# A change to a kernel

A Trainium2 kernel in raw Bass. Each change is traced through the code before it is run; then its result is given, and at the end why.

## The inputs

From the reference program:

~~~python
kernel_name = 'mk_metaformer_d2_conv_nchw384_r4_8709e0'
~~~

The reference program's inputs, by name, type and shape:

~~~text
x: float32 [4, 96, 56, 56]
L0_conv_w_v: float32 [96, 1, 3, 3]
L0_conv_b_v: float32 [96]
L0_conv_w_q: float32 [96, 1, 3, 3]
L0_conv_b_q: float32 [96]
L0_conv_w_k: float32 [96, 1, 3, 3]
L0_conv_b_k: float32 [96]
L0_conv_w_off1: float32 [96, 1, 3, 3]
L0_conv_b_off1: float32 [96]
L0_conv_ln_g: float32 [96]
L0_conv_ln_b: float32 [96]
L0_conv_w_off2: float32 [2, 96]
L0_conv_w_out: float32 [96, 96]
L0_ffn_gate_w: float32 [96, 4]
L0_ffn_gate_b: float32 [4]
L0_ffn_w1: float32 [4, 96, 384]
L0_ffn_b1: float32 [4, 384]
L0_ffn_w2: float32 [4, 384, 96]
L0_ffn_b2: float32 [4, 96]
L1_conv_w77: float32 [96, 1, 7, 7]
L1_conv_b77: float32 [96]
L1_conv_w53: float32 [96, 1, 5, 3]
L1_conv_b53: float32 [96]
L1_conv_w35: float32 [96, 1, 3, 5]
L1_conv_b35: float32 [96]
L1_conv_w7w: float32 [96, 1, 1, 7]
L1_conv_w7h: float32 [96, 1, 7, 1]
L1_conv_w5w: float32 [96, 1, 1, 5]
L1_conv_w5h: float32 [96, 1, 5, 1]
L1_ffn_gate_w: float32 [96, 4]
L1_ffn_gate_b: float32 [4]
L1_ffn_w1: float32 [4, 96, 384]
L1_ffn_b1: float32 [4, 384]
L1_ffn_w2: float32 [4, 384, 96]
L1_ffn_b2: float32 [4, 96]
~~~

## The kernel

This version passes the check below. Parts that the changes do not touch are left out, as marked.

~~~python
import math
from collections import namedtuple
from contextlib import ExitStack
import concourse.bass as bass
from concourse import mybir
F32 = mybir.dt.float32
F32R = mybir.dt.float32r
I32 = mybir.dt.int32
U32 = mybir.dt.uint32
ALU = mybir.AluOpType
ACT = mybir.ActivationFunctionType
AX_X = mybir.AxisListType.X
NB, C, SIDE = 4, 96, 56
PIX = SIDE * SIDE
KSIDE = SIDE // 2
POINTS = KSIDE * KSIDE
E, HID = 4, 384
SCALE = 32 ** -0.5
SUB = 2 * SIDE
NSUB = 4
TILE = NSUB * SUB
TILES = PIX // TILE
SUBS = TILES * NSUB
CHUNKS = E * HID // 128
CPE = HID // 128
G = 3
Q = 4
QPIX = PIX // Q
QROWS = SIDE // Q
QPTS = POINTS // Q
HPTS = QPTS // 2
GQ = 2 * Q
VBLK = QPIX // SUB
YCOL = QPIX // 2
PAD_A, PAD_C = 1, 3
ROWS_A = QROWS + 2 * PAD_A
CG = 6
CGROUPS = C // CG
# ... lines 39 to 41 left out
K_IN, K_OUT = CG * BAND, CG * QROWS
XCOLS = BANDS * SIDE
T_OWN, T_PIX, T_ATT = 4, 5, 7
FILLS = CGROUPS // 2
FILL_STEP, FILL_CHUNK, FILL_PITCH, FILL_MM = 4, 2, 7, 3
LN_C_EPS, LN_T_EPS, TOPK_EPS = 1e-6, 1e-5, 1e-9
LN_EPS = {"c": LN_C_EPS, "f": LN_T_EPS}
PARTS = 4
HID_RING, H_BANKS, Y_BANKS = 4, 2, 2
# ... lines 51 to 55 left out
ATTN_SLOT = {2: 0, 3: 2}
# ... lines 57 to 69 stand in the diff
for _slot, _p in STEPS:
# ... lines 71 to 86 left out
for _i, _step in enumerate(STEPS):
# ... lines 88 to 94 stand in the diff
    return slot if slot >= 0 else None
# ... lines 96 to 112 left out
def metaformer_kernel(nc, a, out):
    with ExitStack() as ctx:
        def sb(name, shape, dt=F32):
            return ctx.enter_context(nc.sbuf_tensor(name, shape, dt))
        def bank(name):
            return ctx.enter_context(nc.psum_tensor(name, [128, 512], F32))
        def sem(name):
            return ctx.enter_context(nc.semaphore(name))
# ... lines 121 to 137 left out
        ident = sb("ident", [128, 128])
# ... lines 139 to 142 left out
        w1h = [sb(f"w1h{l}", [C, E * HID], F32R) for l in range(2)]
        w1l = [sb(f"w1l{l}", [C, E * HID], F32R) for l in range(2)]
        w2 = [sb(f"w2_{l}", [128, CHUNKS, C]) for l in range(2)]
# ... lines 146 to 167 left out
        w_a, b_a, w_c, w53, w35, w7, w5, b_c = views(all_w)
        toep_own = sb("toep_own", [128, T_OWN * 7 * K_OUT])
# ... lines 170 to 179 left out
        ln_cm = [sb(f"ln_cm{i}", [C, TILE]) for i in range(2)]
        xh = sb("xh", [C, XRING * TILE], F32R)
# ... lines 182 to 190 stand in the diff
                  toep_own[0:C, 0:E * HID]]
        SE = E * SUBS
# ... lines 193 to 202 left out
        xq = x_mem[:, 0:G * ROWS_A * SIDE].rearrange("p (g n) -> p g n", g=G)
        xt = x_mem[0:K_IN, :].rearrange("p (r g x) -> p r g x", g=CGROUPS, r=BANDS)
        vq_mem = sb("vq_mem", [128, 2 * G * QPIX])
        value = vq_mem[:, 0:G * QPIX].rearrange("p (g n) -> p g n", g=G)
        query = vq_mem[:, G * QPIX:2 * G * QPIX].rearrange("p (g n) -> p g n", g=G)
        kon_mem = sb("kon_mem", [128, 2 * G * QPTS + 4 * 2 * G * 128])
        key = kon_mem[:, 0:G * QPTS].rearrange("p (g n) -> p g n", g=G)
        off = kon_mem[:, G * QPTS:2 * G * QPTS].rearrange("p (g n) -> p g n", g=G)
        off_t = kon_mem[0:HPTS, 2 * G * QPTS:2 * G * QPTS + 2 * G * 128].rearrange("p (h n) -> p h n", h=2)
# ... lines 212 to 234 left out
        res_mem = sb("res_mem", [128, CGROUPS * XCOLS])
        x_res = res_mem[0:C, 0:PIX]
        acc = [m[0:K_OUT, 0:CGROUPS * XCOLS].rearrange("p (g n) -> p g n", g=CGROUPS) for m in (vq_mem, res_mem)]
# ... lines 238 to 243 stand in the diff
                    return part_t[:, (g - g0) * 7 + dx].rearrange("p c r -> p (c r)")
        h_ps = [bank(f"h_ps{i}") for i in range(H_BANKS)]
# ... lines 246 to 248 left out
        score_ps = lg_ps[0:SUB, 0:SE].rearrange("p (e s) -> p e s", e=E)
# ... lines 250 to 255 stand in the diff
        w1_split = sem("w1_split")
# ... lines 257 to 283 left out
        y_used = sem("y_used")
        gate_ld = [sem(f"gate_ld{i}") for i in range(2)]
        res_ld = sem("res_ld")
        summed = sem("summed")
# ... lines 288 to 293 left out
        gates_st = [[sem(f"gates_st{u}_{i}") for i in range(2)] for u in range(SLOTS)]
# ... lines 295 to 300 stand in the diff
        o_var = sem("o_var")
# ... lines 302 to 309 left out
        attn_st = [sem(f"attn_st{q}") for q in range(Q)]
# ... lines 311 to 320 stand in the diff
        at_order = [("attn", 0), ("attn", 1), ("attn", 2), ("gen", 0), ("conv", 0), ("attn", 3), ("gen", 1),
                    ("conv", 1), ("conv", 2), ("conv", 3)]
# ... lines 323 to 332 stand in the diff
        LEAD_APPLY, LEAD_BACK, LEAD_MOVE, LEAD_SCORES, LEAD_LATE_MOVE = (3, 9), 8, 9, 10, 4
# ... lines 334 to 336 left out
        XQ_LOADS = [sum(Q + (image in DIRECT) for image in range(b + 1)) for b in range(NB)]
# ... lines 338 to 357 left out
        def tile_cols(m):
            return slice(m * TILE, (m + 1) * TILE)
        def spare(b, i):
            return 2 if b == 0 or b == 1 and i < AT_KEY else 0
        def at_bank(b, i):
            return (at_ps, *y_ps)[i % 3] if spare(b, i) else at_ps
# ... lines 364 to 372 left out
        def _(sp):
# ... lines 374 to 384 left out
            def const(dst, src):
                sp.dma_start(dst, src).then_inc(const_ld, 16)
                const_count[0] += 1
            def load_constants():
# ... lines 389 to 400 stand in the diff
                        sp.dma_start(dst, src).then_inc(taps_ld, 16)
# ... lines 402 to 423 left out
            def store_norm(job):
                if job.kind == "c":
# ... lines 426 to 438 left out
                    sp.dma_start(dst, src).then_inc(norm_st[k, b, job.n % 2], 16)
            def load_quarter(b, q):
# ... lines 441 to 447 stand in the diff
                for i in range(2):
                    sp.wait_ge(norm_st["a", b, i], norm_stores(("a", b), i, TILES - 1 if split else QUARTER_TILES[q]))
                for r0, r1 in ((0, LAST_ROW), (ROWS_A - PAD_A, ROWS_A)) if split else ((0, ROWS_A),):
                    sp.dma_start(xq[q::Q, :, r0 * SIDE:r1 * SIDE], norm["a"][b].rearrange("(g c) n -> c g n", g=G)[
# ... lines 452 to 458 stand in the diff
                        sp.wait_ge(at_free, AT["conv", b - 1] + FILLS)
                for i in range(2):
                    sp.wait_ge(norm_st["c", b, i], norm_stores(("c", b), i, BAND_TILES[r]))
                sp.dma_start(x_mem[0:K_IN, r * CGROUPS * SIDE:(r + 1) * CGROUPS * SIDE],
                             norm["c"][b].rearrange("y (c g) x -> (y c) (g x)", c=CG)[
                                 r * QROWS * CG:(r * QROWS + BAND) * CG]).then_inc(xt_ld, 16)
            def load_gates(u, m, i):
# ... lines 466 to 473 stand in the diff
                sp.dma_start(res[:, :], ffn_src[u][:, tile_cols(m)]).then_inc(res_ld, 16)
            def store_ffn(u, m):
                sp.wait_ge(summed, 3 * (TILES * u + m + 1))
# ... lines 477 to 501 left out
            def load_taps():
                sp.wait_ge(wc_done, 1)
                with nc.allow_non_contiguous_dma("small"):
# ... lines 505 to 515 left out
# ... lines 516 to 522 stand in the diff
            def store_attn(b, q):
                sp.wait_ge(at_free, AT["attn", b] + AT_Y + 2 * (q + 1))
# ... lines 525 to 530 left out
            for (slot, p), after in zip(STEPS, STEPS[1:] + [None]):
# ... lines 532 to 544 left out
# ... lines 545 to 554 stand in the diff
                    load_quarter(0, 2)
# ... lines 556 to 559 left out
                if p == 2 and conv is not None:
                    load_band(conv, 0)
# ... lines 562 to 569 stand in the diff
                    if b == 1:
# ... lines 571 to 576 stand in the diff
                if 6 in stages:
# ... lines 578 to 598 left out
                if (slot, p) == (-1, 1):
                    with nc.allow_non_contiguous_dma("small"):
                        sp.dma_start(ref_pos[:, :], a["c_ref_pos"]).then_inc(w_out_ld, 16)
                        sp.dma_start(ln_gb[:, 0], a["L0_conv_ln_g"].partition_broadcast(HPTS)).then_inc(w_out_ld, 16)
                        sp.dma_start(ln_gb[:, 1], a["L0_conv_ln_b"].partition_broadcast(HPTS)).then_inc(w_out_ld, 16)
                        sp.dma_start(w_off2[:, :], a["L0_conv_w_off2"].partition_broadcast(HPTS)).then_inc(w_out_ld, 16)
                    sp.dma_start(w_out[:, :], a["L0_conv_w_out"]).then_inc(w_out_ld, 16)
# ... lines 606 to 615 stand in the diff
                    if p < TILES - 1:
                        load_gates(u, p + 1, 1)
# ... lines 618 to 623 stand in the diff
# ... lines 624 to 627 left out
        def _(act):
# ... lines 629 to 644 left out
            def move(job):
# ... lines 646 to 655 left out
                if job.kind == "f":
                    tau = f_count(job)
                    if tau >= XRING:
# ... lines 659 to 673 stand in the diff
# ... lines 674 to 684 left out
            def gelu_off(b):
                act.wait_ge(o_step, O_STEPS * b + 5)
                act.activation(o_n[:, :, :], o_n[:, :, :], ACT.Gelu).then_inc(o_gelu, 1)
            def tanh_pos(b):
                act.wait_ge(o_step, O_STEPS * b + 10)
                act.activation(o_pos[:, :, :], o_pos[:, :, :], ACT.Tanh).then_inc(o_tanh, 1)
# ... lines 691 to 693 left out
            def take_gates(u, i):
# ... lines 695 to 701 left out
                act.dma_start(rows, g_tr[i][:, :]).then_inc(gates_st[u][i], 16)
# ... lines 703 to 715 stand in the diff
                if stage == 6 and M2_CHUNK <= c < M2_CHUNK + G:
                    take_m2(b, c - M2_CHUNK)
            for slot, p in STEPS:
                u = ffn_slot(slot)
                stages = attn_stages(slot, p)
                for c in range(CHUNKS):
# ... lines 722 to 732 left out
                    for job in JOBS[slot, p]:
                        if slot < 0 and c == LEAD_APPLY[job.place] or slot >= 0 and c == APPLY and job.place == 0:
# ... lines 735 to 740 stand in the diff
                        exp_scores(*GATE_STEP[slot, p])
# ... lines 742 to 746 left out
        N_CONST = const_count[0]
        @block.gpsimd
        def _(pool):
# ... lines 750 to 763 left out
            def scale_off(b):
                pool.wait_ge(o_var, b + 1)
                pool.tensor_tensor(o_rstd[:, :], o_ve[:, :], minus_half[0:HPTS, :], ALU.pow).then_inc(o_scale, 1)
            def gather(b, first, last):
                pool.wait_ge(o_index, b + 1)
                pool.wait_ge(values_st, 16 * 2 * VBLK * (b + 1))
                pool.wait_ge(pads_done["v"], 16 * NB)
                for i in range(first, last):
                    r, g = i // GQ, i % GQ
                    pool.indirect_dma_start(
                        corner_pairs[:, r, g, :], None,
                        value_pairs[b][0:PIX].rearrange("n i c -> n (i c)"),
                        bass.IndirectOffsetOnAxis(ap=o_idx[:, r, g:g + 1], axis=0)).then_inc(gathered[r], 16)
            for slot, p in STEPS:
# ... lines 778 to 796 stand in the diff
# ... lines 797 to 812 left out
                    pe.wait_ge(at_free, AT["attn", 0] + AT_Y + -(-(job.tile + 1) * TILE // YCOL))
# ... lines 814 to 829 left out
            def scores(job):
                u, m = job.image, job.tile
                if u > 0 and m == GATE_TILES[0][0]:
# ... lines 833 to 839 stand in the diff
                    last = pe.matmul(score_ps[:, :, m * NSUB + s:m * NSUB + s + 1].rearrange("p e s -> p (e s)"),
# ... lines 841 to 860 left out
            def turn(b, i, src, width):
                use(b, max(0, i - spare(b, i)))
                for g in range(G):
                    last = pe.transpose(at_bank(b, i)[0:width, g * 128:(g + 1) * 128], src(g), ident[:, :])
# ... lines 865 to 879 stand in the diff
                use(b, AT_KV)
# ... lines 881 to 885 left out
            def times_w_out(b, g):
                use(b, AT_M2 + max(0, g - spare(b, AT_M2)))
                pe.matmul(at_bank(b, AT_M2 + g)[:, 0:Q * C], kv[:, g, :], w_exp[:, g, :], start=True, stop=True)\
# ... lines 889 to 907 stand in the diff
# ... lines 908 to 929 left out
            def conv_fill(b, f, i):
# ... lines 931 to 934 left out
                for n in range(FILL_MM * i, min(14, FILL_MM * (i + 1))):
# ... lines 936 to 940 left out
                    if n == 13:
                        last.then_inc(at_full, 1)
            for slot, p in STEPS:
                u = ffn_slot(slot)
# ... lines 945 to 950 stand in the diff
# ... lines 951 to 983 left out
# ... lines 984 to 996 stand in the diff
# ... lines 997 to 1052 left out
            def combine(u, m, e):
                k, l = TILES * u + m, FFN[u][0]
                dve.wait_ge(hid_used, HID_RING + CHUNKS * k + CPE * (e + 1))
                dve.wait_ge(gate_ld[e // 2], 16 * (k + 1))
# ... lines 1057 to 1071 stand in the diff
                dve.wait_ge(res_ld, 16 * (k + 1))
                if m > 0:
                    dve.wait_ge(ffn_st[u], 16 * m)
# ... lines 1075 to 1081 stand in the diff
                order = [(0, 1)] + [(dy, dx) for dy in range(3) for dx in range(3) if (dy, dx) != (0, 1)]
                done = []
                for i, (dy, dx) in enumerate(order):
                    x0 = 1 if dx == 0 else 0
                    x1 = side - 1 if dx == 2 and stride == 1 else side
                    c0 = stride * x0 + dx - 1
                    nr = QROWS // stride
                    src = rows_in[:, dy:dy + stride * (nr - 1) + 1:stride, c0:c0 + stride * (x1 - x0 - 1) + 1:stride]
                    dst = rows_out[:, :, x0:x1]
                    w = w_a[:, n, g, dy * 3 + dx:dy * 3 + dx + 1]
                    def op(i=i, src=src, dst=dst, w=w):
# ... lines 1093 to 1121 stand in the diff
                rows = min(QROWS - i * GEN_RO, GEN_RO)
# ... lines 1123 to 1146 left out
            def add_y(b, i):
                if i == 0:
                    dve.wait_ge(xres_ld, 16 * (b + 1))
                dve.wait_ge(at_full, AT["attn", b] + AT_Y + i + 1)
                cols = slice(i * YCOL, (i + 1) * YCOL)
# ... lines 1152 to 1158 stand in the diff
                    for q in range(Q):
# ... lines 1160 to 1280 left out
            READY = dict(normalize0=2.4, combine0=3.95, split_late=4.2, combine1=6.95, normalize1=7.8, combine2=9.95,
                         split0=10.0, scores=10.6, combine3=12.95, gates=13, sum=13, sum_experts=13, sum_residual=13,
                         end=14)
# ... lines 1284 to 1295 stand in the diff
                    for b, first in enumerate(CONV_SLOT):
# ... lines 1297 to 1300 left out
            for slot, p in STEPS:
# ... lines 1302 to 1316 left out
                if 1 in jobs:
# ... lines 1318 to 1325 stand in the diff
                for i, name in enumerate(order):
                    till = len(ops) * sum(share[:i + 1]) // sum(share)
                    if at == 0 and till > 0 and 0 in by_stage:
                        dve.wait_ge(xq_ld, 16 * XQ_LOADS[by_stage[0]])
                        dve.wait_ge(xq_direct, 16 * G * sum(image <= by_stage[0] for image in DIRECT))
                    for op in ops[at:till]:
# ... lines 1332 to 1339 stand in the diff
# ... lines 1340 to 1345 left out
                        spread_taps(GEN_STEP[slot, p], ("split_late", "combine1", "normalize1", "combine2").index(name))
# ... lines 1347 to 1361 left out
                    if u is not None:
# ... lines 1363 to 1367 left out
                            sum_experts(u, p)
# ... lines 1369 to 1375 stand in the diff
def _constants():
# ... lines 1377 to 1391 left out
    for name, value in {**inputs, **_constants()}.items():
# ... lines 1393 to 1399 left out
~~~

## The check

Each version is built for the chip and then run in the instruction-level simulator with its race detector on. The run must end, and the outputs must be finite and agree with the reference within bounds. A version can fail by a data race, a semaphore race, a deadlock, NaN or inf, wrong values, a read of memory that it has not written, or a refusal by the build. The simulator fills memory that was never written with NaN and refuses most reads of bytes that still belong to an earlier tile.

## Change 1, to the kernel above

~~~diff
--- before.py
+++ after.py
@@ -57,13 +57,14 @@
 CONV_SLOT = [1, 3, 4, 5]
 LEAD = 13
 START_JOBS = {(-1, 0): [("a0", 0), ("a0", 1)], (-1, 1): [("a0", 2), ("a0", 3)], (-1, 2): [("a0", 4), ("a0", 5)],
-              (-1, 3): [("a0", 6), ("a1", 0)], (-1, 4): [("a1", 1), ("a1", 2)], (-1, 5): [("a1", 3), ("a1", 4)],
-              (-1, 6): [("a1", 5), ("a1", 6)], (-1, 7): [("a2", 0)], (-1, 8): [("a2", 1), ("a2", 2)],
-              (-1, 9): [("a2", 3)], (-1, 10): [("a2", 4), ("f0", 0)], (-1, 11): [("f0", 1), ("f0", 2)],
-              (-1, 12): [("f0", 3)], (0, 0): [("f0", 4), ("f0", 5)], (0, 1): [("f0", 6), ("a2", 5)],
-              (0, 2): [None, ("a2", 6)]}
-START_ATTN = {4: [(0, 0)], 5: [(0, 1)], 6: [(0, 2)], 7: [(0, 3)], 8: [(0, 4)], 9: [(1, 0), (0, 5)], 10: [(1, 1), (0, 6)],
-              11: [(1, 2)], 12: [(1, 3)]}
+              (-1, 3): [("a0", 6), ("a1", 0)], (-1, 6): [("a1", 1), ("a1", 2)], (-1, 7): [("a1", 3), ("a1", 4)],
+              (-1, 8): [("a1", 5), ("a1", 6)], (-1, 9): [("a2", 0), ("a2", 1)], (-1, 10): [("a2", 2), ("f0", 0)],
+              (-1, 11): [("f0", 1), ("f0", 2)], (-1, 12): [("f0", 3), ("f0", 4)], (0, 0): [("f0", 5), ("f0", 6)],
+              (0, 1): [("a2", 3), ("a2", 4)], (0, 2): [("a2", 5), ("a2", 6)]}
+START_ATTN = {4: [(0, 0)], 5: [(0, 1)], 6: [(0, 2)], 7: [(0, 3)], 8: [(0, 4)], 9: [(0, 5)], 10: [(1, 0), (0, 6)],
+              11: [(1, 1)], 12: [(1, 2)]}
+ON_PE = {0: ("off", "query", "key", "query"), 1: ("off", "key")}
+TAPS_OF = {"value": 0, "key": 1, "off": 2, "query": 3}
 STEPS = [(-1, p) for p in range(LEAD)] + [(slot, p) for slot in range(SLOTS) for p in range(TILES)]
 Job = namedtuple("Job", "n place kind image tile norm step")
 JOBS, PLACED = {}, []
@@ -88,7 +89,7 @@
     LATE[_step] = [job for job in JOBS[STEPS[_i - 1]] if job.place == 1] if _i > 0 else []
 DIRECT = (0, 2, 3)
 GATE_TILES = ((0, 4), (4, TILES))
-GATE_STEP = {(-1, LEAD - 1): (0, 0), (0, 1): (0, 1),
+GATE_STEP = {(-1, LEAD - 1): (0, 0), (0, 0): (0, 1),
              **{(slot, TILES - 2 + part): (slot + 1, part) for slot in range(SLOTS - 1) for part in range(2)}}
 GATE_TURN = {after: GATE_STEP[step] for step, after in zip(STEPS, STEPS[1:]) if step in GATE_STEP}
 def ffn_slot(slot):
@@ -182,9 +183,9 @@
         xl = sb("xl", [C, XRING * TILE], F32R)
         hidden = [sb(f"hidden{i}", [128, TILE]) for i in range(HID_RING)]
         w_out_q = hidden[0][0:C, 0:C * Q]
-        gate_t = [sb(f"gate_t{i}", [C, 2, TILE]) for i in range(2)]
+        gate_t = [sb(f"gate_t{i}", [128, 2, TILE]) for i in range(2)]
         part = sb("part", [C, E, TILE])
-        pair = sb("pair", [C, 2, TILE])
+        pair = sb("pair", [128, 2, TILE])
         res = sb("res", [C, TILE])
         ffn_out = sb("ffn_out", [C, TILE])
         raw_w1 = [part[:, :, :].rearrange("p e n -> p (e n)")[:, 0:E * HID],
@@ -238,6 +239,12 @@
         toep_parts = []
         for mem, g0, n in ((toep_own, 0, T_OWN), (pix_mem, T_OWN, T_PIX), (kon_mem, T_OWN + T_PIX, T_ATT)):
             toep_parts.append((g0, n, mem[0:K_IN, 0:n * 7 * K_OUT].rearrange("p (t c r) -> p t c r", c=CG, r=QROWS)))
+        def in_blocks(*mems):
+            return [mem[:, 128 * i:128 * i + 128] for mem, n in mems for i in range(n)]
+        diag = {"off": in_blocks(*[(gate_t[i][:, :, :].rearrange("p i n -> p (i n)"), 7) for i in range(2)],
+                                 (pair[:, :, :].rearrange("p i n -> p (i n)"), 7), (hidden[1], 3), (hidden[2], 3)),
+                "key": in_blocks((w2[1][:, :, :].rearrange("p j d -> p (j d)"), 9), (toep_own, 18)),
+                "query": in_blocks((res_mem, 27))}
         def toep(g, dx):
             for g0, n, part_t in toep_parts:
                 if g0 <= g < g0 + n:
@@ -250,6 +257,7 @@
         ident_ld = sem("ident_ld")
         taps_ld = sem("taps_ld")
         const_ld = sem("const_ld")
+        late_ld = sem("late_ld")
         w_out_ld = sem("w_out_ld")
         taps_spread = sem("taps_spread")
         taps_set = sem("taps_set")
@@ -295,6 +303,9 @@
         xq_ld = sem("xq_ld")
         xq_direct = sem("xq_direct")
         a_step = sem("a_step")
+        diag_set = sem("diag_set")
+        cv_full = sem("cv_full")
+        cv_free = sem("cv_free")
         at_full = sem("at_full")
         at_free = sem("at_free")
         o_step = sem("o_step")
@@ -311,10 +322,22 @@
         acc_ld = [sem(f"acc_ld{i}") for i in range(PARTS)]
         xt_ld = sem("xt_ld")
         conv_st = [sem(f"conv_st{b}") for b in range(NB)]
-        A_TAPS, Q_TAPS = G * 27, G * 9
-        A_ALL = A_TAPS + Q_TAPS
+        A_PARTS = [("value",), ("value", "query")] + [("value", "off", "key", "query")] * (NB - 2)
+        A_AT, A_END = [], []
+        for parts_on_dve in A_PARTS:
+            at = A_END[-1] if A_END else 0
+            A_AT.append({name: at + G * 9 * i for i, name in enumerate(parts_on_dve)})
+            A_END.append(at + G * 9 * len(parts_on_dve))
+        CV_AT = {}
+        for b, names in ON_PE.items():
+            for i, name in enumerate(names):
+                CV_AT.setdefault((b, name), []).append(sum(G * len(ON_PE[image]) for image in range(b)) + G * i)
+        CV_END = [sum(G * len(ON_PE[image]) for image in range(b + 1)) for b in ON_PE]
+        DIAGS = ("off", "query", "key")
         AT_USES = 2 + VBLK + 2 + 1 + G + 2 * Q
-        AT_VAL, AT_OFF, AT_KEY, AT_KV, AT_M2, AT_Y = 0, VBLK, 2 + VBLK, 4 + VBLK, 5 + VBLK, 5 + VBLK + G
+        AT_KEY, AT_KV, AT_M2, AT_Y = 2 + VBLK, 4 + VBLK, 5 + VBLK, 5 + VBLK + G
+        AT_OFF = [0 if b in ON_PE else VBLK for b in range(NB)]
+        AT_VAL = [2 if b in ON_PE else 0 for b in range(NB)]
         GEN_RO = 4
         GEN = -(-QROWS // GEN_RO)
         GEN_STEP = {(1, 3): 0, (3, 3): 1}
@@ -323,10 +346,9 @@
         at_size = {"attn": AT_USES, "gen": GEN, "conv": FILLS}
         AT = {user: sum(at_size[kind] for kind, _ in at_order[:i]) for i, user in enumerate(at_order)}
         O_STEPS, G_STEPS, VAL_STEPS = 19, 12, 6
-        A_VAL, A_FIRST = G * 9, G * 18
         TURNS, KEY_TURNS = 3, 5
         KV_CHUNK, M2_CHUNK, Y_CHUNK = 1, 2, 5
-        Q_ROUNDS = {4: (0, 9)}, {4: (0, 5), 5: (5, 8), 6: (8, 9)}
+        Q_ROUNDS = {4: (0, 5), 5: (5, 8), 6: (8, 9)}
         TURN_IN, LEAD_TURN_IN = (1, 6), (1, 8)
         APPLY, BACK, MOVE, SCORES = 6, 7, 8, 9
         LATE_APPLY, LATE_BACK, LATE_MOVE, LATE_SCORES = 1, 2, 3, 5
@@ -389,12 +411,18 @@
                 with nc.allow_non_contiguous_dma("small"):
                     for l in range(2):
                         f = f"L{l}_ffn_"
-                        const(raw_w1[l].rearrange("p (e h) -> p e h", e=E), a[f + "w1"].rearrange("e d h -> d e h"))
-                        const(w2[l][:, :, :], a[f + "w2"].rearrange("e (j p) d -> p (e j) d", p=128))
+                        if l == 0:
+                            const(raw_w1[l].rearrange("p (e h) -> p e h", e=E), a[f + "w1"].rearrange("e d h -> d e h"))
+                            const(w2[l][:, :, :], a[f + "w2"].rearrange("e (j p) d -> p (e j) d", p=128))
                         const(b1[l][:, :], a[f + "b1"].rearrange("e (j p) -> p (e j)", p=128))
                         const(b2[l][:, :], a[f + "b2"].rearrange("e d -> d e"))
                         const(gate_w[l][:, :], a[f + "gate_w"])
                         const(gate_b[l][:, :], a[f + "gate_b"].partition_broadcast(SUB))
+            def load_late_weights():
+                sp.wait_ge(cv_full, CV_END[-1])
+                sp.dma_start(raw_w1[1].rearrange("p (e h) -> p e h", e=E), a["L1_ffn_w1"].rearrange("e d h -> d e h"))\
+                    .then_inc(late_ld, 16)
+                sp.dma_start(w2[1][:, :, :], a["L1_ffn_w2"].rearrange("e (j p) d -> p (e j) d", p=128)).then_inc(late_ld, 16)
             def load_tap_rows(n):
                 with nc.allow_non_contiguous_dma("small"):
                     for dst, src in tap_rows[:n]:
@@ -441,7 +469,8 @@
                 if b == 0:
                     sp.wait_ge(pads_done["a"], 16 * 2)
                 else:
-                    sp.wait_ge(a_step, A_ALL * b)
+                    sp.wait_ge(a_step, A_END[b - 1])
+                    sp.wait_ge(cv_full, CV_END[min(b, len(ON_PE)) - 1])
                 if b == 3:
                     sp.wait_ge(at_free, AT["conv", 0] + FILLS)
                 split = b in DIRECT and q == Q - 1
@@ -452,7 +481,7 @@
                         :, :, q * QPIX + r0 * SIDE:q * QPIX + r1 * SIDE]).then_inc(xq_ld, 16)
             def load_band(b, r):
                 if r == 0:
-                    sp.wait_ge(a_step, A_ALL * (3 if b == 0 else NB))
+                    sp.wait_ge(a_step, A_END[2 if b == 0 else NB - 1])
                     if b == 0:
                         sp.wait_ge(pads_done["c"], 16 * 2)
                     else:
@@ -466,8 +495,10 @@
                 rows = gates_dram[u].rearrange("(e t) -> e t", e=E)
                 if i == 0 and m in (GATE_TILES[0][0], GATE_TILES[1][0]):
                     sp.wait_ge(gates_st[u][m > 0], 16)
+                if u == 0 and m == 0:
+                    sp.wait_ge(cv_full, CV_END[-1])
                 sp.wait_ge(y_used, Y_BANKS * i + E * (TILES * u + m))
-                sp.dma_start(gate_t[i][:, :, :], rows[2 * i:2 * i + 2, tile_cols(m)].partition_broadcast(C))\
+                sp.dma_start(gate_t[i][0:C, :, :], rows[2 * i:2 * i + 2, tile_cols(m)].partition_broadcast(C))\
                     .then_inc(gate_ld[i], 16)
             def load_res(u, m):
                 sp.wait_ge(summed, 3 * (TILES * u + m))
@@ -516,7 +547,7 @@
                     at = CG * (QROWS - 1)
                     sp.dma_start(pick[:, at:at + CG * 7], a["c_ident"][0:CG * 7, 0:CG * 7]).then_inc(pick_ld, 16)
             def store_values(b, j):
-                sp.wait_ge(at_free, AT["attn", b] + AT_VAL + j + 1)
+                sp.wait_ge(at_free, AT["attn", b] + AT_VAL[b] + j + 1)
                 for side in range(2):
                     sp.dma_start(value_pairs[b][1 - side:PIX + 1 - side, side].rearrange(
                         "(q j p) c -> j p q c", q=Q, p=SUB)[j], v_tok[:, :, j, :]).then_inc(values_st, 16)
@@ -545,10 +576,9 @@
                 if slot < 0 and p == 3:
                     load_quarter(0, 0)
                     load_quarter(0, 1)
-                if 0 in stages and stages[0] > 0:
-                    for q in range(Q):
-                        if q < 2 or slot < 0:
-                            load_quarter(stages[0], q)
+                if 0 in stages and slot >= 0:
+                    for q in range(2):
+                        load_quarter(stages[0], q)
                 for job in LATE[slot, p]:
                     store_norm(job)
                 if slot < 0 and p == 3:
@@ -562,8 +592,8 @@
                     load_band(conv, 1)
                 if p == 3 and conv is not None:
                     load_band(conv, 3)
-                if any(stage == (5 if b == 1 else 4) for stage, b in stages.items()):
-                    b = stages[5 if 5 in stages and stages[5] == 1 else 4]
+                if any(stage == (5 if b in ON_PE else 4) for stage, b in stages.items()):
+                    b = stages[5 if 5 in stages and stages[5] in ON_PE else 4]
                     for q in range(Q):
                         if b > 0:
                             sp.wait_ge(attn_st[q], 16 * b)
@@ -571,6 +601,8 @@
                         for job in PLACED:
                             if from_attn(job):
                                 sp.wait_ge(ln_turned, job.n + 1)
+                    if b == 0:
+                        sp.wait_ge(cv_full, CV_END[0])
                     sp.dma_start(x_res[:, :], x_in[b]).then_inc(xres_ld, 16)
                 if u is not None and p < TILES - 1:
                     load_gates(u, p + 1, 0)
@@ -606,10 +638,13 @@
                     sp.dma_start(q_mask[:, :], a["c_q_mask"]).then_inc(w_out_ld, 16)
                 if (slot, p) == (-1, 4):
                     load_constants()
-                if (slot, p) == (-1, 7):
+                if (slot, p) == (-1, 5):
                     for image in range(NB):
                         sp.dma_start(value_pairs[image][0, 0:1], zeros[0:1, 0:C]).then_inc(pads_done["v"], 16)
                     zero_pads("c")
+                if (slot, p) == (-1, 9):
+                    for q in range(Q):
+                        load_quarter(1, q)
                 if (slot, p) == (1, 1):
                     load_taps()
                 if u is not None:
@@ -618,6 +653,8 @@
                     store_ffn(u, p)
                     if p < TILES - 1:
                         load_res(u, p + 1)
+                if (slot, p) == (0, 0):
+                    load_late_weights()
                 if (slot, p) in CONV_STORE:
                     store_conv(*CONV_STORE[slot, p])
                 if (slot, p) in ACC_LOAD:
@@ -659,15 +696,27 @@
                         act.wait_ge(h_full, CHUNKS * (tau - XRING + 1))
                     act.copy(xh[:, ring(tau)], lb_ps[0:C, 0:TILE])
                 act.copy(ln_cm[n % 2][:, :], lb_ps[0:C, 0:TILE]).then_inc(ln_moved, 1)
+            def make_diag(name, g):
+                for t in range(9):
+                    ins = act.activation(diag[name][9 * g + t], ident[:, :], ACT.Copy,
+                                         scale=w_a[:, TAPS_OF[name], g, t:t + 1])
+                ins.then_inc(diag_set, 1)
+            def take_conv(b, name, turn, g):
+                n = CV_AT[b, name][turn] + g
+                act.wait_ge(cv_full, n + 1)
+                size = QPIX // 2 if name == "query" else QPTS
+                dst = {"off": off, "key": key, "query": query}[name][:, g, turn * size:(turn + 1) * size]
+                act.activation(dst, h_ps[n % H_BANKS][:, 0:size], ACT.Identity,
+                               bias=b_a[:, TAPS_OF[name], g:g + 1]).then_inc(cv_free, 1)
             def full(b, i):
                 act.wait_ge(at_full, AT["attn", b] + i + 1)
             def take_off(b, h):
-                full(b, AT_OFF + h)
-                act.copy(off_t[:, h, :], at_bank(b, AT_OFF + h)[0:HPTS, 0:G * 128]).then_inc(at_free, 1)
+                full(b, AT_OFF[b] + h)
+                act.copy(off_t[:, h, :], at_bank(b, AT_OFF[b] + h)[0:HPTS, 0:G * 128]).then_inc(at_free, 1)
             def take_value(b, j):
-                full(b, AT_VAL + j)
+                full(b, AT_VAL[b] + j)
                 act.copy(v_tok[:, :, j, :].rearrange("p q c -> p c q"),
-                         at_bank(b, AT_VAL + j)[0:SUB, 0:G * 128].rearrange("p (c q) -> p c q", q=Q)).then_inc(at_free, 1)
+                         at_bank(b, AT_VAL[b] + j)[0:SUB, 0:G * 128].rearrange("p (c q) -> p c q", q=Q)).then_inc(at_free, 1)
             def take_key(b, h):
                 full(b, AT_KEY + h)
                 act.copy(key_t[:, h, :], at_bank(b, AT_KEY + h)[0:HPTS, 0:G * 128]).then_inc(at_free, 1)
@@ -703,13 +752,27 @@
             def attention(b, stage, c):
                 if stage == 2 and TURNS <= c < TURNS + VBLK:
                     take_value(b, c - TURNS)
-                if stage == 2 and TURNS + VBLK <= c < TURNS + VBLK + 2:
-                    take_off(b, c - TURNS - VBLK)
-                if stage == 3 and c == 5:
-                    gelu_off(b)
-                if stage == 3 and c == 11:
-                    tanh_pos(b)
-                if stage == 4 and c in (KEY_TURNS, KEY_TURNS + 1):
+                if b in ON_PE:
+                    if (b, stage) in ((0, 0), (1, 1)) and c in (2, 5, 6):
+                        take_conv(b, "off", 0, (2, 5, 6).index(c))
+                    if stage == 1 and c in ((0, 1), (8, 10))[b]:
+                        take_off(b, ((0, 1), (8, 10))[b].index(c))
+                    if (b, stage) in ((0, 1), (0, 3)) and c in (5, 8, 11):
+                        take_conv(b, "query", stage // 2, (5, 8, 11).index(c))
+                    if stage == 2 and c == 9:
+                        gelu_off(b)
+                    if stage == 2 and c in ((9, 10, 11), (0, 1, 2))[b]:
+                        take_conv(b, "key", 0, ((9, 10, 11), (0, 1, 2))[b].index(c))
+                    if stage == 2 and c == (10 if b == 0 else 11):
+                        tanh_pos(b)
+                else:
+                    if stage == 2 and TURNS + VBLK <= c < TURNS + VBLK + 2:
+                        take_off(b, c - TURNS - VBLK)
+                    if stage == 3 and c == 5:
+                        gelu_off(b)
+                    if stage == 3 and c == 11:
+                        tanh_pos(b)
+                if stage == (3 if b == 0 else 4) and c in (KEY_TURNS, KEY_TURNS + 1):
                     take_key(b, c - KEY_TURNS)
                 if stage == 6 and c == KV_CHUNK:
                     take_kv(b)
@@ -735,6 +798,13 @@
                             apply(job)
                         if c == (MOVE if slot >= 0 else LEAD_MOVE) and job.place == 0:
                             move(job)
+                    if (slot, p) == (-1, 3) and c == 10:
+                        for g in range(G):
+                            make_diag("off", g)
+                    if (slot, p) == (-1, 4) and c in (1, 3, 6):
+                        make_diag("query", (1, 3, 6).index(c))
+                    if (slot, p) == (-1, 4) and c in (8, 9, 10):
+                        make_diag("key", c - 8)
                     for b, stage in stages:
                         attention(b, stage, c)
                     if (slot, p) in GATE_STEP and c == (8, 10)[GATE_STEP[slot, p][1] or GATE_STEP[slot, p][0] == 0]:
@@ -778,19 +848,28 @@
                 stages = attn_stages(slot, p)
                 jobs = {job.place: job for job in JOBS[slot, p]}
                 stages = {stage: b for b, stage in stages}
-                if 3 in stages:
-                    scale_off(stages[3])
+                chain_stage = 2 if stages.get(2) in ON_PE else 3
+                if chain_stage in stages and (chain_stage == 2 or stages[3] not in ON_PE):
+                    scale_off(stages[chain_stage])
                 if 0 in jobs:
                     scale_rows(jobs[0])
-                if 4 in stages:
+                if 3 in stages and stages[3] == 0:
+                    gather(0, 4, 8)
+                if 4 in stages and stages[4] == 0:
+                    gather(0, 12, 2 * GQ)
+                if 4 in stages and stages[4] > 0:
                     gather(stages[4], 4, 8)
-                if 5 in stages:
+                if 5 in stages and stages[5] > 0:
                     gather(stages[5], 13, 2 * GQ)
                 if 1 in jobs:
                     scale_rows(jobs[1])
-                if 3 in stages:
+                if 2 in stages and stages[2] in ON_PE:
+                    gather(stages[2], 0, 4)
+                if 3 in stages and stages[3] == 0:
+                    gather(0, 8, 12)
+                if 3 in stages and stages[3] not in ON_PE:
                     gather(stages[3], 0, 4)
-                if 4 in stages:
+                if 4 in stages and stages[4] > 0:
                     gather(stages[4], 8, 13)
         @block.tensor
         def _(pe):
@@ -833,7 +912,7 @@
                     pe.wait_ge(g_moved, 2 * u)
                 if m == GATE_TILES[1][0]:
                     pe.wait_ge(g_scores_read, 2 * u + 1)
-                if m == GATE_TILES[1][0] + 1:
+                if m == GATE_TILES[1][0] + (u > 0):
                     pe.wait_ge(g_moved, 2 * u + 1)
                 pe.wait_ge(ln_moved, job.n + 1)
                 for s in range(NSUB):
@@ -865,15 +944,21 @@
                 last.then_inc(at_full, 1)
             def turn_off(b, h):
                 if h == 0:
-                    pe.wait_ge(a_step, A_ALL * b + A_FIRST)
-                turn(b, AT_OFF + h, lambda g: off[:, g, h * HPTS:(h + 1) * HPTS], HPTS)
+                    if b in ON_PE:
+                        pe.wait_ge(cv_free, CV_AT[b, "off"][0] + G)
+                    else:
+                        pe.wait_ge(a_step, A_AT[b]["key"])
+                turn(b, AT_OFF[b] + h, lambda g: off[:, g, h * HPTS:(h + 1) * HPTS], HPTS)
             def turn_value(b, j):
                 if j == 0:
-                    pe.wait_ge(a_step, A_ALL * b + A_VAL)
-                turn(b, AT_VAL + j, lambda g: value[:, g, j * SUB:(j + 1) * SUB], SUB)
+                    pe.wait_ge(a_step, A_AT[b]["value"] + G * 9)
+                turn(b, AT_VAL[b] + j, lambda g: value[:, g, j * SUB:(j + 1) * SUB], SUB)
             def turn_key(b, h):
                 if h == 0:
-                    pe.wait_ge(a_step, A_ALL * b + A_TAPS)
+                    if b in ON_PE:
+                        pe.wait_ge(cv_free, CV_AT[b, "key"][0] + G)
+                    else:
+                        pe.wait_ge(a_step, A_AT[b]["query"])
                 turn(b, AT_KEY + h, lambda g: key[:, g, h * HPTS:(h + 1) * HPTS], HPTS)
             def keys_values(b):
                 pe.wait_ge(val_done, b + 1)
@@ -889,19 +974,54 @@
                     .then_inc(at_full, 1)
             def times_query(b, i):
                 if i == 0:
-                    pe.wait_ge(a_step, A_ALL * (b + 1))
+                    if "query" in ON_PE.get(b, ()):
+                        pe.wait_ge(cv_free, CV_AT[b, "query"][-1] + G)
+                    else:
+                        pe.wait_ge(a_step, A_END[b])
                 q, h = i // 2, i % 2
                 use(b, AT_Y + max(0, i - spare(b, AT_Y)))
                 for g in range(G):
                     last = pe.matmul(at_bank(b, AT_Y + i)[0:C, 0:YCOL], m2[:, g, q * C:(q + 1) * C],
                                      query[:, g, h * YCOL:(h + 1) * YCOL], start=(g == 0), stop=(g == G - 1))
                 last.then_inc(at_full, 1)
+            def tap_conv(b, name, turn, g):
+                n = CV_AT[b, name][turn] + g
+                if n == CV_AT[b, "off"][0]:
+                    pe.wait_ge(xq_ld, 16 * XQ_LOADS[b])
+                    pe.wait_ge(xq_direct, 16 * G * sum(image <= b for image in DIRECT))
+                if turn == 0:
+                    pe.wait_ge(diag_set, G * DIAGS.index(name) + g + 1)
+                if n >= H_BANKS:
+                    pe.wait_ge(cv_free, n - H_BANKS + 1)
+                stride = 1 if name == "query" else 2
+                side, nr = SIDE // stride, QROWS // 2
+                ps = h_ps[n % H_BANKS][:, 0:nr * side].rearrange("p (r x) -> p r x", x=side)
+                rows = xq[:, g, :].rearrange("p (r x) -> p r x", x=SIDE)
+                order = [(0, 1)] + [(dy, dx) for dy in range(3) for dx in range(3) if (dy, dx) != (0, 1)]
+                for i, (dy, dx) in enumerate(order):
+                    x0, x1 = 1 if dx == 0 else 0, side - 1 if dx == 2 and stride == 1 else side
+                    c0, r0 = stride * x0 + dx - 1, turn * nr + dy
+                    last = pe.matmul(ps[:, :, x0:x1], diag[name][9 * g + dy * 3 + dx],
+                                     rows[:, r0:r0 + stride * (nr - 1) + 1:stride, c0:c0 + stride * (x1 - x0 - 1) + 1:stride],
+                                     start=(i == 0), stop=(i == 8))
+                last.then_inc(cv_full, 1)
             def attention(b, stage, c):
+                if b in ON_PE:
+                    if (b, stage) in ((0, 0), (1, 1)) and c in (1, 2, 3):
+                        tap_conv(b, "off", 0, c - 1)
+                    if stage == 1 and c in ((0, 1), (8, 10))[b]:
+                        turn_off(b, ((0, 1), (8, 10))[b].index(c))
+                    if (b, stage) in ((0, 1), (0, 3)) and c in (3, 5, 8):
+                        tap_conv(b, "query", stage // 2, (3, 5, 8).index(c))
+                    if stage == 2 and c in ((10, 10, 11), (0, 1, 2))[b]:
+                        for g in range(G):
+                            if ((10, 10, 11), (0, 1, 2))[b][g] == c:
+                                tap_conv(b, "key", 0, g)
                 if stage == 2 and TURNS <= c < TURNS + VBLK:
                     turn_value(b, c - TURNS)
-                if stage == 2 and TURNS + VBLK <= c < TURNS + VBLK + 2:
+                if b not in ON_PE and stage == 2 and TURNS + VBLK <= c < TURNS + VBLK + 2:
                     turn_off(b, c - TURNS - VBLK)
-                if stage == 4 and c in (KEY_TURNS, KEY_TURNS + 1):
+                if stage == (3 if b == 0 else 4) and c in (KEY_TURNS, KEY_TURNS + 1):
                     turn_key(b, c - KEY_TURNS)
                 if stage == 6:
                     if c == KV_CHUNK:
@@ -945,6 +1065,7 @@
                 stages = attn_stages(slot, p)
                 if (slot, p) == (0, 0):
                     pe.wait_ge(at_free, AT["attn", 1] + AT_KEY)
+                    pe.wait_ge(cv_free, CV_END[-1])
                 if u is not None:
                     pe.wait_ge(split, TILES * u + p + 1)
                 for c in range(CHUNKS):
@@ -984,13 +1105,15 @@
         @block.vector
         def _(dve):
             dve.sem_inc(y_used, Y_BANKS)
-            def split_weights():
-                dve.wait_ge(const_ld, 16 * N_CONST)
-                for l in range(2):
-                    raw = raw_w1[l]
-                    dve.tensor_copy(w1h[l][:, :], raw).then_inc(w1_split, 1)
-                    dve.wait_ge(w1_split, 2 * l + 1)
-                    dve.tensor_tensor(w1l[l][:, :], raw, w1h[l][:, :].bitcast(F32), ALU.subtract).then_inc(w1_split, 1)
+            def split_weights(l):
+                if l == 0:
+                    dve.wait_ge(const_ld, 16 * N_CONST)
+                else:
+                    dve.wait_ge(late_ld, 16 * 2)
+                raw = raw_w1[l]
+                dve.tensor_copy(w1h[l][:, :], raw).then_inc(w1_split, 1)
+                dve.wait_ge(w1_split, 2 * l + 1)
+                dve.tensor_tensor(w1l[l][:, :], raw, w1h[l][:, :].bitcast(F32), ALU.subtract).then_inc(w1_split, 1)
             def expand_w_out():
                 dve.wait_ge(w_out_ld, 16 * 6)
                 dve.tensor_copy(w_out_q.rearrange("p (c q) -> p c q", q=Q),
@@ -1057,15 +1180,15 @@
                 if e == 0:
                     dve.wait_ge(summed, 3 * k)
                 dve.scalar_tensor_tensor(part[:, e, :], y_ps[e % Y_BANKS][0:C, 0:TILE], b2[l][:, e:e + 1],
-                                         gate_t[e // 2][:, e % 2, :], ALU.add, ALU.mult).then_inc(y_used, 1)
+                                         gate_t[e // 2][0:C, e % 2, :], ALU.add, ALU.mult).then_inc(y_used, 1)
             def sum_pairs(u, m):
                 k = TILES * u + m
                 dve.wait_ge(y_used, Y_BANKS + E * (k + 1))
-                dve.tensor_tensor(pair[:, :, :], part[:, 0:2, :], part[:, 2:4, :], ALU.add).then_inc(summed, 1)
+                dve.tensor_tensor(pair[0:C, :, :], part[:, 0:2, :], part[:, 2:4, :], ALU.add).then_inc(summed, 1)
             def sum_experts(u, m):
                 k = TILES * u + m
                 dve.wait_ge(summed, 3 * k + 1)
-                dve.tensor_tensor(part[:, 0, :], pair[:, 0, :], pair[:, 1, :], ALU.add).then_inc(summed, 1)
+                dve.tensor_tensor(part[:, 0, :], pair[0:C, 0, :], pair[0:C, 1, :], ALU.add).then_inc(summed, 1)
             def sum_residual(u, m):
                 k = TILES * u + m
                 dve.wait_ge(summed, 3 * k + 2)
@@ -1075,7 +1198,7 @@
                 elif u > 0:
                     dve.wait_ge(ffn_st[u - 1], 16 * TILES)
                 dve.tensor_tensor(ffn_out[:, :], part[:, 0, :], res[:, :], ALU.add).then_inc(summed, 1)
-            def taps3(out_ap, in_ap, n, g, base, at, step, stride):
+            def taps3(out_ap, in_ap, n, g, at, step, stride):
                 side = SIDE // stride
                 rows_in = in_ap.rearrange("p (r x) -> p r x", x=SIDE)
                 rows_out = out_ap.rearrange("p (r x) -> p r x", x=side)
@@ -1093,29 +1216,26 @@
                         if i == 0:
                             ins = dve.tensor_scalar(dst, src, w, b_a[:, n, g:g + 1], ALU.mult, ALU.add)
                         else:
-                            dve.wait_ge(a_step, base + at + step * (i - 1) + 1)
+                            dve.wait_ge(a_step, at + step * (i - 1) + 1)
                             ins = dve.scalar_tensor_tensor(dst, src, w, dst, ALU.mult, ALU.add)
                         ins.then_inc(a_step, 1)
                     done.append(op)
                 return done
             def attn_taps(b, stage):
-                base = A_ALL * b
                 srcs = [xq[:, g, 0:ROWS_A * SIDE] for g in range(G)]
-                q0, q1 = Q_ROUNDS[b > 0].get(stage, (0, 0))
-                lists, more = [], []
+                q0, q1 = Q_ROUNDS.get(stage, (0, 0))
+                lists, more, at = [], [], A_AT[b]
                 if stage < 2:
-                    lists = [taps3(value[:, g, :], srcs[g], 0, g, base, g, 2, 1)[0 if stage == 0 else 6:6 if stage == 0 else 9]
-                             for g in range(2)]
+                    lists = [taps3(value[:, g, :], srcs[g], 0, g, at["value"] + g, 2, 1)[
+                        0 if stage == 0 else 6:6 if stage == 0 else 9] for g in range(2)]
                 if stage == 1:
-                    more = taps3(value[:, 2, :], srcs[2], 0, 2, base, 18, 1, 1)
-                if stage == 2:
-                    lists = [taps3(off[:, g, :], srcs[g], 2, g, base, A_VAL + g, 3, 2) for g in range(G)]
-                if stage == 3:
-                    lists = [taps3(key[:, g, :], srcs[g], 1, g, base, A_FIRST + g, 3, 2) for g in range(G)]
-                    more = [op for some in zip(*[taps3(query[:, g, :], srcs[g], 3, g, base, A_TAPS + g, 3, 1)[q0:q1]
-                                                 for g in range(G)]) for op in some]
-                if stage > 3:
-                    lists = [taps3(query[:, g, :], srcs[g], 3, g, base, A_TAPS + g, 3, 1)[q0:q1] for g in range(G)]
+                    more = taps3(value[:, 2, :], srcs[2], 0, 2, at["value"] + 18, 1, 1)
+                if stage == 2 and "off" in at:
+                    lists = [taps3(off[:, g, :], srcs[g], 2, g, at["off"] + g, 3, 2) for g in range(G)]
+                if stage == 3 and "key" in at:
+                    lists = [taps3(key[:, g, :], srcs[g], 1, g, at["key"] + g, 3, 2) for g in range(G)]
+                if stage > 3 and "query" in at:
+                    lists = [taps3(query[:, g, :], srcs[g], 3, g, at["query"] + g, 3, 1)[q0:q1] for g in range(G)]
                 return [op for some in zip(*lists) for op in some] + more
             def spread_taps(n, i):
                 dve.wait_ge(at_full, AT["gen", n] + i + 1)
@@ -1152,7 +1272,7 @@
                 dve.tensor_tensor(x_res[:, cols], at_bank(b, AT_Y + i)[0:C, 0:YCOL], x_res[:, cols], ALU.add).then_inc(at_free, 1)
             def norm_off(b):
                 base = AT["attn", b]
-                dve.wait_ge(at_free, base + AT_OFF + 2)
+                dve.wait_ge(at_free, base + AT_OFF[b] + 2)
                 link = chain(b, 0)
                 v = off_t[:, :, :].rearrange("p h (c q) -> p h q c", q=Q)
                 for h in range(2):
@@ -1284,12 +1404,13 @@
             TAPS_BEFORE = dict(normalize0=3, combine0=3, split_late=0, combine1=9, normalize1=6, combine2=1, split0=0,
                                scores=1, combine3=8, gates=0, sum=1, sum_experts=0, sum_residual=0, end=4)
             none = dict.fromkeys(ORDER, 0)
-            TAPS_OF = {0: dict(none, normalize1=4, combine2=6, combine3=8, end=6), 6: dict(none, normalize0=1),
+            TAPS_SLOT = {0: dict(none, normalize1=4, combine2=6, combine3=8, end=6), 6: dict(none, normalize0=1),
                        2: dict(none, normalize0=3, combine0=3, combine1=9, normalize1=6)}
-            TAPS_LEAD = {0: dict(none, combine2=1, end=1), 2: dict(none, combine0=1, split_late=1),
-                         3: dict(none, combine0=2, end=3), 4: dict(none, combine1=1)}
+            TAPS_LEAD = {0: dict(none, combine2=1, end=1)}
             BESIDE = {(2, "end"): norm_off, (3, "normalize0"): apply_off, (3, "combine1"): offsets,
                       (3, "combine3"): positions}
+            BESIDE_LEAD = {(2, "normalize0"): norm_off, (2, "combine1"): apply_off, (2, "combine2"): offsets,
+                           (2, "combine3"): positions}
             Y_BEFORE = {"combine1": (0,), "normalize1": (1, 2), "combine2": (3, 4), "combine3": (5, 6), "end": (7,)}
             def fills_before(slot, p, name):
                 for f in range(FILLS):
@@ -1318,8 +1439,8 @@
                     here.add("normalize1")
                 before = TAPS_BEFORE
                 for stage in by_stage:
-                    if ops and stage in (TAPS_OF if slot >= 0 else TAPS_LEAD):
-                        before = (TAPS_OF if slot >= 0 else TAPS_LEAD)[stage]
+                    if ops and stage in (TAPS_SLOT if slot >= 0 else TAPS_LEAD):
+                        before = (TAPS_SLOT if slot >= 0 else TAPS_LEAD)[stage]
                 order = ORDER if slot >= 0 else ORDER_LEAD
                 share = [before[name] if name in here else 0 for name in order]
                 at = 0
@@ -1332,8 +1453,9 @@
                         op()
                     at = till
                     for b, stage in stages:
-                        if (stage, name) in BESIDE:
-                            BESIDE[stage, name](b)
+                        beside = BESIDE_LEAD if b in ON_PE else BESIDE
+                        if (stage, name) in beside:
+                            beside[stage, name](b)
                         if stage == 5 and name == "combine1":
                             sample_row(b, 0)
                         if stage == 5 and name == "combine3":
@@ -1369,7 +1491,9 @@
                         if name == "sum_residual":
                             sum_residual(u, p)
                 if (slot, p) == (-1, 9):
-                    split_weights()
+                    split_weights(0)
+                if (slot, p) == (0, 1):
+                    split_weights(1)
                 if (slot, p) == (-1, 8):
                     expand_w_out()
                     fold_taps()
~~~

### Trace

1. Hunks in order.
- START_JOBS, START_ATTN: job places and image stages in the lead. Adds ON_PE, TAPS_OF.
- GATE_STEP: gate part (0,1) moves from step (0,1) to (0,0).
- gate_t, pair: 96 to 128 partitions.
- diag: 27 blocks of 128 columns each, laid over gate_t, pair, hidden[1], hidden[2], w2[1], toep_own, res_mem.
- Semaphores late_ld, diag_set, cv_full, cv_free.
- A_AT, A_END, CV_AT, CV_END, AT_OFF, AT_VAL by image. Q_ROUNDS flattened.
- SP: late weights, load_quarter, load_band, load_gates, x_res and zero pads re-timed.
- ACT: make_diag, take_conv, new chunk positions.
- Pool: scale_off and gather by stage.
- PE: the g_moved wait for u = 0 moves to m = 4, tap_conv added, turn waits changed.
- DVE: split_weights(l), partition slices, taps3 offsets, BESIDE_LEAD.

2. Do the diag blocks fit? gate_t holds 2*448 = 896 columns, exactly 7 blocks; pair the same. hidden has 448 columns and takes 3 blocks (384). That is 7+7+7+3+3 = 27. w2[1] is 12*96 = 1152, which is 9 blocks. toep_own is 4*7*84 = 2352, and 18 blocks need 2304. res_mem needs 27*128 = 3456; with four bands its width is 16*4*56 = 3584. All fit. gate_t and pair needed 128 partitions, and the diff gives them that.

3. Counts. CV_AT for image 0: off 0, query 3, key 6, query again 9. Image 1: off 12, key 15. CV_END = [12, 18]. A_PARTS gives A_END = [27, 81, 189, 297]. PE issue order is off 0..2 at p=4, query 3..5 at p=5, key 6..8 at p=6, query 9..11 at p=7, off 12..14 at p=11, key 15..17 at p=12. ACT takes them in the same order, so `n = CV_AT[b, name][turn] + g` matches both streams.

4. PSUM. `h_ps[n % H_BANKS]` with `pe.wait_ge(cv_free, n - H_BANKS + 1)` reuses a bank only after its take. The largest output is 7*56 = 392 fp32, under 512. The first tap (0,1) has dx = 1 and covers every column with start=True; later taps are subsets and accumulate. This matches the first_mm rule that the Trainium skill gives on its PSUM page. Before FFN matmuls, `pe.wait_ge(cv_free, CV_END[-1])` covers both banks.

5. Could key convolution block at p=6? PE c=10 issues n=6,7 and c=11 issues n=8, which needs cv_free 7. ACT at c=9 waits for n=6, and PE reaches c=10 after value turns at c=3..9. ACT's take_value(6) precedes its key take in the same chunk. No cycle in the convolution alone.

6. Is image 1's missing stage 3 harmful? START_ATTN ends at `12: [(1, 2)]`. For image 1 the chain and `gather(stages[2], 0, 4)` now sit at stage 2, key turns at stage 4, and query taps at stages 4 to 6. Nothing printed for image 1 needs stage 3.

7. Overwrites of diag. load_gates waits `cv_full, CV_END[-1]`; late weights wait for the same 18; x_res for image 0 waits 12, after the last query use. xq for image 1 waits a_step 27 and cv_full 12. These close. Whether ACT has been ordered behind the writer of w_a before make_diag at (-1,3) lies in omitted lines; no wait stands in make_diag.

8. Late weights: SP loads them in (0,0), DVE splits them at the end of (0,1). No wait of the PE on w1_split is printed; a wait for 4 before the first hidden matmul would be a cycle, a per-layer wait would not. It stays open.

9. Gate scores. The list position in START_JOBS is the place, as `(0, 2): [None, ("a2", 6)]` before the change shows. In a slot, place 0 is applied at `APPLY` = 6, moved at 8 and scored at `SCORES` = 9. A place-1 job is turned at c=6 (`TURN_IN = (1, 6)`) and carried by `LATE` into the next step: LATE_APPLY 1, LATE_BACK 2, LATE_MOVE 3, LATE_SCORES 5.

10. Before the change f0 tile 6 was place 0 of (0,1): scored at (0,1) c=9, and exp_scores(0,1) ran at (0,1) c=10. After it, `(0, 0): [("f0", 5), ("f0", 6)]` puts tile 6 at place 1. Its scores come at (0,1) c=5. Yet `(0, 0): (0, 1)` in GATE_STEP places exp_scores(0,1), which covers GATE_TILES[1] = (4, 7), in (0,0) at c = (8,10)[1] = 10.

11. Is tile 6 perhaps finished inside (0,0)? ACT prints `slot >= 0 and c == APPLY and job.place == 0` for apply, and `move(job)` also only with `job.place == 0`. So tile 6 is neither applied nor moved by ACT in (0,0). PE scores begin with `pe.wait_ge(ln_moved, job.n + 1)`, so they cannot run earlier than ACT's step (0,1), c=3. ACT's stream has exp_scores at (0,0) c=10 in front of that move.

12. Consequence: exp_scores must wait for the last score of tile 6, though its wait line is omitted. That score waits for ln_moved from ACT's later instruction. ACT waits for PE and PE for ACT: a cycle on every schedule. PE also stops, since ACT's later gelus stand behind the blocked wait. Were there no score wait at all, the columns of tile 6 would be unwritten instead; a semaphore count for seven tiles is the far likelier form.

13. Does the part 0 gate show the same fault? Tile 3 is place 0 of (-1,12), moved at LEAD_MOVE = 9, scored at LEAD_SCORES = 10, exponentiated at c = 10. It closes. Tile 4 is late, scored at (0,0) c=5, and its new g_moved 1 wait needs the part 0 gate turn in (0,0), whose chunk is omitted.

14. Ranking. The tile 6 cycle is certain in order from the printed placement, apart from the omitted wait inside exp_scores. The possible w1_split cycle would also be a hang, met at the first hidden matmul. The w_a ordering for make_diag is only possible. The forecast is a hang in step (0,0), with ACT at exp_scores(0,1).

Verdict before the run: it deadlocks (chance of passing: 24 in 100).

### Result

The version deadlocked.

~~~text
DeadlockException: Deadlock detected!
simulate(): machine quiescent with 13 timeline(s) still parked — deadlock:
  Core 0: DVE waits for PE, PE waits for ACT, ACT waits for DVE.
  Core 0: DVE is stuck at I-13537 (TensorTensor, kernel.py:1366): scored (Sem132) is 6 and must be >= 7. PE I-6455 (Matmult, kernel.py:919) would add 1, but comes 40 instructions after I-6401, where PE is stuck; 49 more instructions would add to it.
  Core 0: PE is stuck at I-6401 (Matmult, kernel.py:928): gelu_done (Sem151) is 13 and must be >= 14. ACT I-1952 (Activation, kernel.py:789) would add 1, but comes 3 instructions after I-1949, where ACT is stuck; 660 more instructions would add to it.
  Core 0: ACT is stuck at I-1949 (Activation, kernel.py:742): g_step (Sem166) is 12 and must be >= 14. DVE I-13539 (TensorReduce, kernel.py:1369) would add 1, but comes 1 instruction after I-13537, where DVE is stuck; 179 more instructions would add to it.
  Core 0: SP is stuck at I-262 (DMACopy, kernel.py:501): y_used (Sem153) is 5 and must be >= 6. DVE I-13551 (TensorS
~~~

## Trying a fix

Steps 10 to 12 found it: `scored` is 6, not 7, because tile 6 is scored in (0,1). One link differs: ACT waits for DVE's `g_step` 14, and DVE waits for the score. Part 1 belongs in (0,1); g_moved and the other GATE_STEP pairs stay.

~~~diff
--- before.py
+++ after.py
@@ -90,5 +90,5 @@
 DIRECT = (0, 2, 3)
 GATE_TILES = ((0, 4), (4, TILES))
-GATE_STEP = {(-1, LEAD - 1): (0, 0), (0, 0): (0, 1),
+GATE_STEP = {(-1, LEAD - 1): (0, 0), (0, 1): (0, 1),
              **{(slot, TILES - 2 + part): (slot + 1, part) for slot in range(SLOTS - 1) for part in range(2)}}
 GATE_TURN = {after: GATE_STEP[step] for step, after in zip(STEPS, STEPS[1:]) if step in GATE_STEP}
~~~

Tile 6 is scored at (0,1) c=5, before ACT's exponentials at c=10, and GATE_TURN moves to (0,2), ahead of the gates for tile 4. The message shows tiles 4 and 5 scored, so the earlier g_moved wait already passed. What remains is a fault hidden behind this one: the second w1_split pair, the late weights, or image 1's stages in slot 0. These rest partly on left-out lines, so some doubt stays. Chance of passing: 77 in 100.

The patched version passed the check.

The run confirms that part 1 of the gates in (0,1) closes the cycle, and that no second fault the check can see lay behind it; it was not run on a chip. The patch cures the fault without added waits. It gives up one part of the change, the earlier exponentials, gates and turn of part 1. The `g_moved` hunk passed with it, but no run tested that hunk alone.

## Why change 1 failed

Each engine passes its waits in program order, so a wait cannot be met by an instruction that stands behind it in the cycle. The rule comes from the code and the message. Before the change, part 1 stood in the step that scores tile 6, which protected these lines. A chip would hang too, since the Trainium skill's pages give each engine one instruction stream and name unsatisfiable waits as a cause of kernel hangs.

The trace in hindsight. The forecast was right, decided by steps 10 and 11.

Step 12 is false in its link: "exp_scores must wait for the last score of tile 6" and "ACT waits for PE". ACT waits for DVE, and DVE waits for the score, so the cycle has three engines. PE stops at a matmul on a left-out line, on ACT's gelu count, before it reaches the score; the ln_moved wait is not what holds it. That step rested on an omitted wait.

Steps 7, 8 and 13 left doubts over `w_a`, `w1_split` and `g_moved`. The patched version keeps all that code and passes, so none of them fails the check.

To carry over. When jobs are moved between steps or places, or a dependent step is moved earlier, work out for the last job of the group the step and chunk where its late half is issued, and compare that with the consumer's place on every engine in the chain.
